# A change to a kernel

A Trainium2 kernel in raw Bass. Each change is traced through the code before it is run; then its result is given, and at the end why.

## The inputs

From the reference program:

~~~python
kernel_name = 'mk_xattn_ffn_d1_seqx_r4_b9a22c'
~~~

The reference program's inputs, by name, type and shape:

~~~text
x: float32 [4, 512, 512]
ctx_1024: float32 [4, 512, 256]
L0_xattn_Wq: float32 [512, 512]
L0_xattn_bq: float32 [512]
L0_xattn_Wk: float32 [256, 512]
L0_xattn_bk: float32 [512]
L0_xattn_Wv: float32 [256, 512]
L0_xattn_bv: float32 [512]
L0_xattn_Wkv_dca: float32 [256, 1024]
L0_xattn_bkv_dca: float32 [1024]
L0_xattn_qn_w: float32 [32]
L0_xattn_qn_b: float32 [32]
L0_xattn_kn_w: float32 [32]
L0_xattn_kn_b: float32 [32]
L0_xattn_kn_dca_w: float32 [32]
L0_xattn_kn_dca_b: float32 [32]
L0_xattn_Wo: float32 [512, 512]
L0_xattn_bo: float32 [512]
L0_ffn_lut: float32 [16]
L0_ffn_gate_idx: int32 [1376, 512]
L0_ffn_up_idx: int32 [1376, 512]
L0_ffn_down_idx: int32 [512, 1376]
~~~

## The kernel

This version passes the check below. Parts that the changes do not touch are left out, as marked.

~~~python
from contextlib import ExitStack
import concourse.bass as bass
from concourse import mybir
F32 = mybir.dt.float32
F16 = mybir.dt.float16
I32 = mybir.dt.int32
ALU = mybir.AluOpType
ACT = mybir.ActivationFunctionType
AX_X = mybir.AxisListType.X
AX_XY = mybir.AxisListType.XY
P = 128
B, S, D = 4, 512, 512
KD = 256
H, HD = 16, 32
DCA = 16
INTER = 1376
NLUT = 16
T = S // P
KQ, KC = D // P, KD // P
G = H * HD // P
HG = P // HD
NU = 2 * T
NQ = T * G
NS = 2 * NQ
NR = 2 * G * T
IT = -(-INTER // P)
LAST = INTER - (IT - 1) * P
WCOLS = 2 * KQ * INTER + IT * D
NCH = 3 * IT
NJ, NR4 = 4, 4
STAGES, EARLY = 4, 2
QK_SCALE = float(HD) ** -0.5
WS = 256.0
EPS_X, EPS_H = 1e-5, 1e-6
SQ = HD + 1
PARAMS = ("qw", "qb", "kw", "kb", "kw0", "kb0")
assert NJ * NR4 == NLUT and T == 4 and HG * HD == P
def block_at(it):
    return WCOLS if it == IT else it * (2 * KQ * P + D)
def gate_up_at(which, i, it):
    return block_at(it) + (which * KQ + i) * (P if it < IT - 1 else LAST)
def down_at(it):
    return block_at(it + 1) - D
CHUNKS = [span for it_ in range(IT) for span in (
    (block_at(it_), gate_up_at(1, 0, it_)), (gate_up_at(1, 0, it_), down_at(it_)), (down_at(it_), block_at(it_ + 1)))]
S_ONE = NU + 1
S_SHIFT = S_ONE + NS
S_TWO = S_SHIFT + 2
DOWN_PARTS = ((0, 2), (2, 4), (4, 6), (6, 8), (8, IT))
PIECES = ([(kind, it, half) for it in range(IT) for kind in ("gate", "up") for half in (0, 1)]
          + [("down", t, part) for t in range(T) for part in range(len(DOWN_PARTS))])
PER_SLOT = {2: 1, 3: 2, 4: 1, 5: 2, 6: 1, 7: 1, 8: 2}
PER_SLOT.update({S_ONE + m: 1 for m in range(NS)})
PER_SLOT.update({S_SHIFT: 4, S_SHIFT + 1: 2})
PER_SLOT.update({S_TWO + n_: 1 for n_ in range(G * T)})
FFN_FROM = {slot: sum(c for o, c in PER_SLOT.items() if o < slot) for slot in PER_SLOT}
assert sum(PER_SLOT.values()) == len(PIECES)
def pieces_in(slot):
    return PIECES[FFN_FROM[slot]:FFN_FROM[slot] + PER_SLOT[slot]] if slot in PER_SLOT else []
def slot_of(piece):
    return next(slot for slot in sorted(PER_SLOT) if piece in pieces_in(slot))
def later(slot, lag):
    return min(slot - (slot - S_ONE) % 2 + lag, S_SHIFT) if S_ONE <= slot < S_SHIFT else slot
TANH_AT = {it: later(slot_of(("gate", it, 1)), 1) for it in range(IT)}
USE_AT = {it: later(slot_of(("gate", it, 1)), 3) for it in range(IT)}
H_AT = {it: later(slot_of(("up", it, 1)), 3) for it in range(IT)}
H_AT[IT - 1] = S_SHIFT + 1
EVAC_AT = {t: slot_of(("down", t, len(DOWN_PARTS) - 1)) for t in range(T)}
LOOKUPS = {S_ONE + 2 * i + 1: 1 for i in range(NQ)}
LOOKUPS.update({S_SHIFT + 1: 1})
LOOKUPS.update({S_TWO + n_: 1 for n_ in range(G * T)})
LOOKUP_FROM = {slot: sum(c for o, c in LOOKUPS.items() if o < slot) for slot in LOOKUPS}
assert sum(LOOKUPS.values()) == NCH
def lookups_in(slot):
    return range(LOOKUP_FROM[slot], LOOKUP_FROM[slot] + LOOKUPS[slot]) if slot in LOOKUPS else ()
NORM_AT = {0: 0, 3: 1, 6: 2, 9: 3}
TURN_AT = {2: 0, 5: 1, 8: 2, 11: 3}
KEY_TILES = (1, 2, 3, 0)
def tile_of_unit(u):
    return u if u < T else KEY_TILES[u - T]
def nth(batch, per, k):
    base, ahead = batch
    return base * per + (ahead * per + k)
def xattn_ffn(nc, A, out):
    nc.disable_value_cache = True
    ctx = ExitStack()
    with ctx:
        def sb(name, shape, dt):
            return ctx.enter_context(nc.sbuf_tensor(name, shape, dt))
        wf_hi = sb("wf_hi", [P, WCOLS], F16)
        wf_lo = sb("wf_lo", [P, WCOLS], F16)
# ... lines 92 to 119 left out
        def cut(n):
            a = at[0]
            at[0] += n
            assert at[0] <= words, at[0]
            return arena[:, a:a + n]
        def tiles16(n):
            return [cut(n * S // 2).bitcast(F16).rearrange("p (k s) -> p k s", k=n) for _ in range(2)]
# ... lines 127 to 132 left out
        v_sb = cut(T * D).rearrange("p (t n) -> p t n", t=T)
        ctx_raw = arena[:, a_v:a_v + KC * S]
        a_p = at[0]
        probs = [cut(HG * S).rearrange("p (j s) -> p j s", j=HG) for _ in range(2)]
# ... lines 137 to 167 left out
        at[0] = a_xT2
        st_d = cut(KC * 2 * D).rearrange("p (k n) -> p k n", k=KC)
        assert at[0] <= a_aug
        at[0] = a_xT2
        st_o = cut(G * D)
        x_first = [xs[0], xs[1], x2[:, 0, :], x2[:, 1, :]]
        at[0] = a_x
        wide = lambda: cut(NR4 * 256).bitcast(F16)
        oh_late = [wide() for _ in range(2)]
        l_rep = [wide() for _ in range(2)]
        l_oh = [wide() for _ in range(2)] + oh_late
        ctx_first = cut(KC * S)
        assert at[0] <= a_s
        at[0] = a_s
        sum_q = cut(KQ * H).rearrange("p (k h) -> p k h", k=KQ)
        sum_b, sum_k = cut(H), cut(KC * H)
        sum_d = cut(KC * H).rearrange("p (k h) -> p k h", k=KC)
        sel_b = cut(4)
        bvm, bvd = cut(G), cut(G)
        st_b = cut(D)
        st_ln = cut(len(PARAMS) * HD).rearrange("p (n d) -> p n d", d=HD)
        sel_ln = cut(len(PARAMS) * HD).rearrange("p (n d) -> p n d", d=HD)
        STEP = block_at(1)
        c_at = WCOLS - D
        i_at = c_at - STAGES * 2 * STEP
        l_idx = [wf_lo[:, i_at + i * 2 * STEP:i_at + (i + 1) * 2 * STEP].bitcast(I32) for i in range(STAGES)]
        l_c = [wf_lo[:, c_at + i * P:c_at + (i + 1) * P].rearrange("p (q k) -> p q k", q=NJ) for i in range(2)]
        l_small = wf_lo[:, c_at + 2 * P:WCOLS].bitcast(F32)
        eye4, eye4b = l_small[:, 0:32], l_small[:, 32:64]
        lut_w, lut_l, l_j = (l_small[:, 64 + 4 * i:68 + 4 * i] for i in range(3))
        lut_h = l_small[:, 76:78].bitcast(F16)
        assert i_at >= 0
        ps = ctx.enter_context(nc.psum_tensor("ps", [P, 8, 512], F32))
        SC, VB, TB, AB, FB = 0, 0, 2, 4, 6
        XB = AB + 1
        LB2 = (TB, TB + 1, FB, FB + 1)
        LB0 = (VB, VB + 1, TB, TB + 1)
        ps16 = lambda bank: ps[:, bank, :].bitcast(F16)
        pair_bank = lambda m: SC + 2 * (m % 3)
        proj_bank = lambda u, first: AB + (u % 4 if first else (u + 1) % 2)
        names = """wq_in0 wq_in1 wq_in2 wq_in3 wk_in wv_in wd_in wo_in bias_in ln_in bv_in lut_in idx_in0 idx_in1 idx_in2 idx_in3
            idx_16 rep_in0 rep_in1
            ident_set eye_set caug_zero ind_set selb_set sel_set pat_set pool_chain dve_chain lut_ready j_set pick_set par_set bvs_set
            wq_sum wq_cent wq_hi wq_lo wk_sum wk_cent wk_hi wk_lo wv_hi wv_lo wd_sum wd_cent wd_hi wd_lo wo_hi wo_lo
            b_sum b_cent b_hi b_lo
            sq_eps oh_set oh_used l_out
            x_in0 x_in1 x_in2 x_in3 ctx_in res_in0 res_in1 res_in2 res_in3 out_stored0 out_stored1 out_stored2 out_stored3
            cT_hi cT_lo c0_zero c0_set
            stat1 mean1 var1 rstd1 xn1 ps1 hi1 lo1 st1 xt1 stat2 mean2 var2 rstd2 xn2 ps2 hi2 lo2 st2 xt2
            proj_done v_done v_evac sq_set hsum_set hrstd_set qn_set tr_ps tr_hi tr_lo
            S_done max_set S_exp dca_max sd_set ed_set den_set ln_set shift_set c_hi c_set aug_ps aug_set
            ST_done probs_set pv_done aT_hi aT_lo wo_done x2_set
            gate_done up_done tanh_set gate_used h_set h_hi h_lo down_done down_evac""".split() + [f"idx_out{it}" for it in range(IT)]
        s = {n: ctx.enter_context(nc.semaphore(n)) for n in names}
        heads = lambda a: a.rearrange("p (h d) -> p h d", d=HD)
        rows = lambda it: P if it < IT - 1 else LAST
        row = lambda name, lo, hi: A[name][lo:hi].rearrange("(o n) -> o n", o=1)
        idx16 = nc.dram_tensor("idx16", (P, WCOLS), F16, kind="Internal").ap()
        block = ctx.enter_context(nc.Block())
        @block.sync
        def _(sp):
            def load_x(t, src, dst):
                sp.dma_start(dst, src).then_inc(s[f"x_in{t}"], 16)
            flat = A["x"].rearrange("b s n -> (b s n)")
            flat_out = out.rearrange("b s n -> (b s n)")
            tile_of = lambda a, first: a[bass.ds(first, P * D)].rearrange("(p n) -> p n", n=D)
            xaddr = lambda base, ahead, t: base * (S * D) + (ahead * (S * D) + t * (P * D))
            def load_idx(it):
                if it >= STAGES:
                    sp.wait_ge(s["idx_16"], it - STAGES + 1)
                m = rows(it)
                gate_up = A["idx"][:, 0:2 * KQ * INTER].rearrange("p (i n) -> p i n", i=2 * KQ)[:, :, it * P:it * P + m]
                down = A["idx"][:, 2 * KQ * INTER + it * D:2 * KQ * INTER + (it + 1) * D]
                dst = l_idx[it % STAGES]
                sp.dma_start(dst[:, 0:2 * KQ * m].rearrange("p (i n) -> p i n", i=2 * KQ), gate_up).then_inc(s[f"idx_in{it % STAGES}"], 16)
                sp.dma_start(dst[:, 2 * KQ * m:2 * KQ * m + D], down).then_inc(s[f"idx_in{it % STAGES}"], 16)
            def store_idx(it):
                cols = slice(block_at(it), block_at(it + 1))
                sp.wait_ge(s["idx_16"], it + 1)
                sp.dma_start(idx16[:, cols], wf_hi[:, cols]).then_inc(s[f"idx_out{it}"], 16)
                if it + STAGES < IT:
                    load_idx(it + STAGES)
            def load_rep(c):
                lo, hi = CHUNKS[c]
                if c % 3 == 0:
                    sp.wait_ge(s[f"idx_out{c // 3}"], 16)
                if c >= 2:
                    sp.wait_ge(s["oh_set"], NJ * (c - 1))
                src = idx16[:, lo:hi].rearrange("(g k) n -> k g n", g=NR4)
                for r in range(NR4):
                    dst = l_rep[c % 2][r * 32:(r + 1) * 32, 0:NR4 * (hi - lo)].rearrange("p (g n) -> p g n", g=NR4)
                    sp.dma_start(dst, src).then_inc(s[f"rep_in{c % 2}"], 16)
# ... lines 260 to 268 left out
            sp.dma_start(st_kv[1].rearrange("p (k n) -> p k n", k=KC), by_chunk("Wv")).then_inc(s["wv_in"], 16)
            sp.dma_start(ctx_first.rearrange("p (k n) -> p k n", k=KC),
                         A["ctxT"][0].rearrange("(k p) n -> p k n", p=P)).then_inc(s["ctx_in"], 16)
            sp.dma_start(st_d, by_chunk("Wkv_dca")).then_inc(s["wd_in"], 16)
# ... lines 273 to 284 left out
            def staged(kind, t, bt):
                sp.wait_ge(s[f"hi{kind}"], (nth(bt, T, t + 1)))
                sp.wait_ge(s[f"st{kind}"], (nth((bt[0], bt[1] - 1) if kind == 1 else bt, T, t + 1)))
            def turn(kind, t):
                st, dst = (x_st, xT) if kind == 1 else (x2_st, xT2)
                for i in range(2):
                    sp.dma_start_transpose(dst[i][:, :, t * P:(t + 1) * P], st[i][t]).then_inc(s[f"xt{kind}"], 16)
# ... lines 292 to 304 left out
            def residual_row(b):
                return A["x"][bass.ds(b, 1)].rearrange("a (t p) n -> p (a t) n", p=P)
            def load_residual(t, src):
                sp.dma_start(x2[:, t, :], src[:, t, :]).then_inc(s[f"res_in{t}"], 16)
            sp.wait_ge(s["oh_used"], NJ * NCH)
            first = residual_row(0)
            for t in range(T):
                load_residual(t, first)
            def load_context(b, done):
                sp.wait_ge(s["pv_done"], done)
                sp.dma_start(ctx_raw.rearrange("p (k n) -> p k n", k=KC),
                             A["ctxT"][bass.ds(b, 1)].rearrange("a (k p) n -> p (a k) n", p=P)).then_inc(s["ctx_in"], 16)
            load_context(1, G * T)
            def store(f, t):
                dst = tile_of(flat_out, (xaddr(f, 0, t)))
                sp.wait_ge(s["down_evac"], (f * T + (t + 1)))
                sp.dma_start(dst, x2[:, t, :]).then_inc(s[f"out_stored{t}"], 16)
            def replace(f, t, src):
                store(f, t)
                sp.wait_ge(s[f"out_stored{t}"], f * 16 + 16)
                load_residual(t, src)
# ... lines 326 to 355 left out
        def _(pool):
            n = [0]
            turns = [0]
            def take_wait():
                turns[0] = turns[0] % 4 + 1
                pool.tensor_tensor(idle[:, turns[0]:turns[0] + 1], mhalf[:, 0:1], mhalf[:, 0:1], ALU.mult)
            def link(ins):
                n[0] += 1
                ins.then_inc(s["pool_chain"], 1)
                pool.wait_ge(s["pool_chain"], n[0])
# ... lines 366 to 394 left out
            def convert(it):
                lo, hi = block_at(it), block_at(it + 1)
                pool.wait_ge(s[f"idx_in{it % STAGES}"], 32 * (it // STAGES + 1))
                pool.tensor_copy(wf_hi[:, lo:hi], l_idx[it % STAGES][:, 0:hi - lo]).then_inc(s["idx_16"], 1)
            def lookup_constants():
                pool.wait_ge(s["lut_in"], 16 * NR4)
                link(pool.tensor_scalar(lut_w, lut_w, WS, 0.0, ALU.mult, ALU.add))
                link(pool.tensor_scalar(lut_h, lut_w, 1.0, 0.0, ALU.mult, ALU.add))
                link(pool.tensor_tensor(lut_l, lut_w, lut_h, ALU.subtract))
                eyes = eye4.unsqueeze(1).to_broadcast([P, NJ, 32])
                pool.tensor_tensor(l_c[0], eyes, lut_h.unsqueeze(2).to_broadcast([P, NJ, 32]), ALU.mult)
                pool.tensor_tensor(l_c[1], eyes, lut_l.unsqueeze(2).to_broadcast([P, NJ, 32]), ALU.mult).then_inc(s["lut_ready"], 1)
            def shift_patterns():
                pool.wait_ge(s["ind_set"], 1)
                pool.tensor_copy(patT[:, 1, :, :], ind[:, :, 0:1].to_broadcast([P, G, P]))
                pool.tensor_copy(patT[:, 0, :, 0:DCA], ind[:, :, 1:2].to_broadcast([P, G, DCA]))
                pool.tensor_copy(patT[:, 0, :, DCA:P], ind[:, :, 0:1].to_broadcast([P, G, P - DCA])).then_inc(s["pat_set"], 1)
            def split_h(f, it):
                m = rows(it)
                pool.wait_ge(s["h_set"], nth(f, IT, it + 1))
                take_wait()
                pool.tensor_scalar(hT[0][0:m, it, :], sg[it % 2][0:m, :], 1.0, 0.0, ALU.mult, ALU.add).then_inc(s["h_hi"], 1)
                pool.wait_ge(s["h_hi"], nth(f, IT, it + 1))
                pool.tensor_tensor(hT[1][0:m, it, :], sg[it % 2][0:m, :], hT[0][0:m, it, :], ALU.subtract).then_inc(s["h_lo"], 1)
            def norm(kind, t, bt):
                i = t % 2
                pool.wait_ge(s[f"var{kind}"], nth(bt, T, t + 1))
                pool.tensor_tensor(xrstd[:, kind - 1, i:i + 1], xvar[:, kind - 1, i:i + 1], mhalf[:, 0:1],
                                   ALU.pow).then_inc(s[f"rstd{kind}"], 1)
            def values_low():
                pool.wait_ge(s["wv_hi"], 1)
                link(pool.tensor_scalar(st_kv[1], st_kv[1], WS, 0.0, ALU.mult, ALU.add))
                pool.tensor_tensor(wv[1][:, :, :].rearrange("p k n -> p (k n)"), st_kv[1],
                                   wv[0][:, :, :].rearrange("p k n -> p (k n)"), ALU.subtract).then_inc(s["wv_lo"], 1)
# ... lines 429 to 441 left out
            def tail(b):
                for t in range(T):
                    norm(2, t, b)
            def core(a, before, between, nxt, prev):
                def rstd(u):
                    pool.wait_ge(s["hsum_set"], nth(a, NU, u + 1))
                    if u >= 2:
                        pool.wait_ge(s["qn_set"], nth(a, NU, u - 1))
                    pool.tensor_tensor(hrstd[:, u % 2, :], hvar[:, u % 2, :], mhalf[:, :], ALU.pow).then_inc(s["hrstd_set"], 1)
                rstd(0)
                if prev is None:
                    norm(1, 3, a)
                else:
                    rstd(1)
                    tail(prev)
                for u in range(NU + 1):
                    before(u)
                    if u + 1 < NU and (u or prev is None):
                        rstd(u + 1)
                    if u == 2:
# ... lines 462 to 466 left out
                for n_ in range(G * T):
                    if nxt is not None and n_ in NORM_AT:
                        norm(1, NORM_AT[n_], nxt)
                    before(S_TWO + n_)
# ... lines 471 to 478 left out
            def prepare(slot):
                if 4 <= slot < 4 + EARLY:
                    convert(slot - 4)
                if slot == S_ONE + 2:
                    shift_patterns()
                if S_ONE <= slot < S_ONE + IT - EARLY:
                    convert(EARLY + slot - S_ONE)
            core((0, 0), nothing, prepare, (0, 1), None)
            def ffn_of(f):
                def between(slot):
                    for it in range(IT):
                        if H_AT[it] == slot:
                            split_h(f, it)
                return between
# ... lines 493 to 499 left out
        def _(act):
# ... lines 501 to 504 left out
            def lookup_out(c):
                lo, hi = CHUNKS[c]
                act.wait_ge(s["oh_used"], NJ * (c + 1))
                if lo < i_at <= hi - 1 or (c == 0 and i_at == 0):
                    act.wait_ge(s["idx_16"], IT)
                act.activation(wf_hi[:, lo:hi], ps[:, FB, 0:hi - lo], ACT.Copy)
                act.activation(wf_lo[:, lo:hi], ps[:, FB + 1, 0:hi - lo], ACT.Copy).then_inc(s["l_out"], 1)
            def tanh(f, it):
                m = rows(it)
                act.wait_ge(s["gate_done"], nth(f, IT, it + 1))
                if it >= 2:
                    act.wait_ge(s["h_lo"], nth(f, IT, it - 1))
                act.activation(sg[it % 2][0:m, :], ps[0:m, FB, :], ACT.Tanh, scale=0.5 / WS).then_inc(s["tanh_set"], 1)
            def turn(kind, t, bank):
                act.wait_ge(s[f"ps{kind}"], t + 1)
                act.activation((xT if kind == 1 else xT2)[0][:, :, t * P:(t + 1) * P],
                               ps[:, bank, :].rearrange("p (k s) -> p k s", k=KQ), ACT.Copy).then_inc(s[f"hi{kind}"], 1)
            def stage(kind, t, bt):
                act.wait_ge(s[f"xn{kind}"], nth(bt, T, t + 1))
                src, st = (xs[t % 2], x_st) if kind == 1 else (ln2[t], x2_st)
                act.activation(st[0][t], src, ACT.Copy).then_inc(s[f"hi{kind}"], 1)
            def context_hi(bt, raw):
                act.wait_ge(s["ctx_in"], nth(bt, 16, 16))
                act.activation(cT[0].rearrange("p k s -> p (k s)"), raw, ACT.Copy).then_inc(s["cT_hi"], 1)
            def tail(b):
                for t in range(T):
                    stage(2, t, b)
            def square(a, u, first):
                act.wait_ge(s["proj_done"], nth(a, NU, u + 1))
                if u >= 2:
                    act.wait_ge(s["hsum_set"], nth(a, NU, u - 1))
                act.activation(sqs[u % 2][:, :, 0:HD], heads(ps[:, proj_bank(u, first), :]), ACT.Square, scale=float(HD) ** -0.5).then_inc(s["sq_set"], 1)
            def core(a, between, nxt, prev):
                def values(t):
                    act.wait_ge(s["v_done"], nth(a, T, t + 1))
                    act.activation(v_sb[:, KEY_TILES[t], :], ps[:, VB + t % 2, :], ACT.Copy, scale=1.0 / WS).then_inc(s["v_evac"], 1)
                def rescale(u):
                    t, dst = tile_of_unit(u), (qT if u < T else kT)[0]
                    act.wait_ge(s["tr_ps"], nth(a, NU, u + 1))
                    if u >= 2:
                        act.wait_ge(s["tr_lo"], nth(a, NU, u - 1))
                    src = ps[:, TB + u % 2, :].rearrange("p (g s) -> p g s", g=G)
                    y = ys[u % 2].rearrange("p (g s) -> p g s", g=G)
                    parts = [(0, P, 0 if u < T else 2)] if u < T or t else [(0, DCA, 4), (DCA, P, 2)]
                    for lo, hi, w in parts:
                        act.activation(y[:, :, lo:hi], src[:, :, lo:hi], ACT.Identity, scale=par[:, w:w + 1], bias=par[:, w + 1:w + 2])
                    for lo, hi, w in parts:
                        last = act.activation(dst[:, :, t * P + lo:t * P + hi], src[:, :, lo:hi], ACT.Identity,
                                              scale=par[:, w:w + 1], bias=par[:, w + 1:w + 2])
                    last.then_inc(s["tr_hi"], 1)
                if prev is not None:
                    square(a, 0, False)
                    square(a, 1, False)
                    tail(prev)
                context_hi(a, ctx_first if prev is None else ctx_raw)
                if prev is None:
                    act.wait_ge(s["par_set"], 1)
                    act.wait_ge(s["bvs_set"], 1)
                for u in range(NU + 1):
                    if 1 <= u < NU - 1:
                        square(a, u + 1, prev is None)
                    if T <= u + 1 < NU:
                        values(u + 1 - T)
                    if u:
                        rescale(u - 1)
                    between(u)
                for m in range(NS):
                    t, p = divmod(m, H // 2)
                    act.wait_ge(s["max_set"], nth(a, NS, m + 1))
                    for j in range(2):
                        h = 2 * p + j
                        sc = ps[:, pair_bank(m) + j, DCA:S]
                        last = act.activation(sc, sc, ACT.Exp, bias=nmax[:, 0, t, h:h + 1], accum_out=den[:, 0, t, h:h + 1])
                    last.then_inc(s["S_exp"], 1)
                    if p == 3 and t:
                        dca_exp(a, t - 1)
                    between(S_ONE + m)
                dca_exp(a, T - 1)
                between(S_SHIFT)
                act.wait_ge(s["S_exp"], nth(a, NS, NS))
                act.activation(warm[:, :], sqs[0][:, 0, HD:SQ], ACT.Ln)
                act.wait_ge(s["den_set"], nth(a, T, T))
                dfl = den[:, :, :, :].rearrange("p a t h -> p (a t h)")
                act.activation(dfl, dfl, ACT.Ln).then_inc(s["ln_set"], 1)
                between(S_SHIFT + 1)
                def attn_hi(g):
                    act.wait_ge(s["pv_done"], nth(a, G * T, T * (g + 1)))
                    act.activation(aT[0][g], ps[:, AB, :], ACT.Identity, bias=bvs[:, g:g + 1]).then_inc(s["aT_hi"], 1)
                for n_ in range(G * T):
                    for p in range(2):
                        r = 2 * n_ + p
                        act.wait_ge(s["ST_done"], nth(a, NR, r + 1))
                        if p == 0 and n_ >= 2:
                            act.wait_ge(s["pv_done"], nth(a, G * T, n_ - 1))
                        bank = SC + 2 * p
                        act.activation(probs[n_ % 2][:, 2 * p:2 * p + 2, :], ps[:, bank:bank + 2, :], ACT.Exp).then_inc(s["probs_set"], 1)
                        if p == 0 and n_ and n_ % T == 0:
                            attn_hi(n_ // T - 1)
                    if nxt is not None and n_ in TURN_AT:
                        stage(1, TURN_AT[n_], nxt)
                    between(S_TWO + n_)
                attn_hi(G - 1)
            def dca_exp(a, t):
                act.wait_ge(s["sd_set"], nth(a, T, t + 1))
                part = sd[:, t * H:(t + 1) * H, :].rearrange("p r k -> p (r k)")
                act.activation(part, part, ACT.Exp).then_inc(s["ed_set"], 1)
            fl = lambda a: a[:, :, :].rearrange("p k n -> p (k n)")
            def query_hi(k):
                act.wait_ge(s["wq_cent"], k + 1)
                act.activation(wq[0][:, k, :], st_q[:, k, :], ACT.Copy, scale=WS).then_inc(s["wq_hi"], 1)
# ... lines 615 to 644 left out
            def ffn_of(f):
                def between(slot):
                    for it in range(IT):
                        if TANH_AT[it] == slot:
                            tanh(f, it)
                return between
# ... lines 651 to 658 left out
        def _(dve):
            n = [0]
            def take_wait():
                dve.memset(idle[:, 0:1], 0.0)
            def link(ins):
                n[0] += 1
                ins.then_inc(s["dve_chain"], 1)
                dve.wait_ge(s["dve_chain"], n[0])
# ... lines 667 to 678 left out
            def use_gate(f, it):
                m = rows(it)
                g = sg[it % 2][0:m, :]
                dve.wait_ge(s["tanh_set"], nth(f, IT, it + 1))
                dve.scalar_tensor_tensor(out=g, in0=g, scalar=1.0, in1=ps[0:m, FB, :], op0=ALU.add, op1=ALU.mult)\
                    .then_inc(s["gate_used"], 1)
            def use_up(f, it):
                m = rows(it)
                g = sg[it % 2][0:m, :]
                dve.wait_ge(s["gate_used"], nth(f, IT, it + 1))
                dve.wait_ge(s["up_done"], nth(f, IT, it + 1))
                dve.scalar_tensor_tensor(out=g, in0=g, scalar=0.5 / (WS * WS), in1=ps[0:m, FB + 1, :], op0=ALU.mult,
                                         op1=ALU.mult).then_inc(s["h_set"], 1)
            def use_down(f, t):
                dve.wait_ge(s["down_done"], nth(f, T, t + 1))
                dve.scalar_tensor_tensor(out=x2[:, t, :], in0=ps[:, FB + t % 2, :], scalar=1.0 / WS, in1=x2[:, t, :],
                                         op0=ALU.mult, op1=ALU.add).then_inc(s["down_evac"], 1)
            def moments(kind, t, bt, src):
                i, kk = t % 2, kind - 1
                if kind == 1:
                    dve.wait_ge(s[f"x_in{t}"], nth(bt, 16, 16))
                else:
                    dve.wait_ge(s["x2_set"], nth(bt, T, t + 1))
                if t >= 2:
                    dve.wait_ge(s[f"xn{kind}"], nth(bt, T, t - 1))
                dve.bn_stats(stat[:, kk, i, :], src).then_inc(s[f"stat{kind}"], 1)
                dve.wait_ge(s[f"stat{kind}"], nth(bt, T, t + 1))
                take_wait()
                dve.bn_aggr(mv[:, kk, i, :], stat[:, kk, i, :]).then_inc(s[f"mean{kind}"], 1)
                dve.wait_ge(s[f"mean{kind}"], nth(bt, T, t + 1))
                dve.tensor_scalar(xvar[:, kk, i:i + 1], mv[:, kk, i, 1:2], EPS_X, None, ALU.add).then_inc(s[f"var{kind}"], 1)
            def standardise(kind, t, bt, src, dst):
                i, kk = t % 2, kind - 1
                dve.wait_ge(s[f"rstd{kind}"], nth(bt, T, t + 1))
                dve.tensor_scalar(dst, src, mv[:, kk, i, 0:1], xrstd[:, kk, i:i + 1], ALU.subtract, ALU.mult)\
                   .then_inc(s[f"xn{kind}"], 1)
            def norm(kind, t, bt):
                src, dst = (xs[t % 2], xs[t % 2]) if kind == 1 else (x2[:, t, :], ln2[t])
                moments(kind, t, bt, src)
                standardise(kind, t, bt, src, dst)
            def stage(kind, t, bt):
                staged = (bt[0], bt[1] - 1) if kind == 1 else bt
                dve.wait_ge(s[f"hi{kind}"], nth(bt, T, t + 1))
                src, st = (xs[t % 2], x_st) if kind == 1 else (ln2[t], x2_st)
                dve.tensor_tensor(st[1][t], src, st[0][t], ALU.subtract).then_inc(s[f"st{kind}"], 1)
            def turn(kind, t, bt, bank):
                dve.wait_ge(s[f"hi{kind}"], nth(bt, T, t + 1))
                cols = slice(t * P, (t + 1) * P)
                x_ = xT if kind == 1 else xT2
                dve.tensor_tensor(x_[1][:, :, cols], ps[:, bank, :].rearrange("p (k s) -> p k s", k=KQ),
                                  x_[0][:, :, cols], ALU.subtract).then_inc(s[f"lo{kind}"], 1)
            def residual(t, bt):
                dve.wait_ge(s[f"res_in{t}"], nth(bt, 16, 16))
                dve.wait_ge(s["wo_done"], nth(bt, T, t + 1))
                dve.scalar_tensor_tensor(out=x2[:, t, :], in0=ps[:, VB + t % 2, :], scalar=1.0 / WS, in1=x2[:, t, :],
                                         op0=ALU.mult, op1=ALU.add).then_inc(s["x2_set"], 1)
            def context_lo(bt, raw):
                fc = lambda a_: a_.rearrange("p k s -> p (k s)")
                dve.wait_ge(s["cT_hi"], nth(bt, 1, 1))
                dve.tensor_tensor(fc(cT[1]), raw, fc(cT[0]), ALU.subtract).then_inc(s["cT_lo"], 1)
            def tail(b):
                for t in range(T):
                    residual(t, b)
                    norm(2, t, b)
            def variance(a, u):
                i = u % 2
                dve.wait_ge(s["sq_set"], nth(a, NU, u + 1))
                if u >= 2:
                    dve.wait_ge(s["hrstd_set"], nth(a, NU, u - 1))
                dve.tensor_reduce(hvar[:, i, :], sqs[i], AX_X, ALU.add).then_inc(s["hsum_set"], 1)
            def normalise(a, u, first):
                dve.wait_ge(s["hrstd_set"], nth(a, NU, u + 1))
                if u >= 2:
                    dve.wait_ge(s["tr_ps"], nth(a, NU, u - 1))
                dve.tensor_tensor(heads(qn[u % 2]), heads(ps[:, proj_bank(u, first), :]),
                                  hrstd[:, u % 2, :].unsqueeze(2).to_broadcast([P, H, HD]), ALU.mult).then_inc(s["qn_set"], 1)
            def core(a, between, nxt, prev):
                def low_half(u):
                    t = tile_of_unit(u)
                    cols = slice(t * P, (t + 1) * P)
                    dst = qT if u < T else kT
                    dve.wait_ge(s["tr_hi"], nth(a, NU, u + 1))
                    dve.tensor_tensor(dst[1][:, :, cols], ys[u % 2].rearrange("p (g s) -> p g s", g=G), dst[0][:, :, cols],
                                      ALU.subtract).then_inc(s["tr_lo"], 1)
                dca = lambda t: sd[:, t * H:(t + 1) * H, :]
                def dca_top(t):
                    if t < T - 1:
                        dve.wait_ge(s["max_set"], nth(a, NS, (t + 1) * H // 2))
                    else:
                        dve.wait_ge(s["max_set"], nth(a, NS, NS))
                    dve.tensor_reduce(nmax[:, 1, t, :], dca(t), AX_X, ALU.max, negate=True).then_inc(s["dca_max"], 1)
                def dca_shift(t):
                    dve.wait_ge(s["dca_max"], nth(a, T, t + 1))
                    dve.tensor_tensor(dca(t), dca(t), nmax[:, 1, t, :].unsqueeze(2).to_broadcast([P, H, DCA]), ALU.add).then_inc(s["sd_set"], 1)
                def dca_sum(t):
                    dve.wait_ge(s["ed_set"], nth(a, T, t + 1))
                    dve.tensor_reduce(den[:, 1, t, :], dca(t), AX_X, ALU.add).then_inc(s["den_set"], 1)
                if prev is not None:
                    variance(a, 0)
                    variance(a, 1)
                    for t in range(T):
                        residual(t, prev)
                        moments(2, t, prev, x2[:, t, :])
                        if t:
                            stage(2, t - 1, prev)
                        standardise(2, t, prev, x2[:, t, :], ln2[t])
                        if t < 2:
                            normalise(a, t, False)
                    stage(2, T - 1, prev)
                for u in range(NU + 1):
                    if 1 <= u < NU - 1:
                        variance(a, u + 1)
                    if (1 if prev is None else 2) <= u < NU:
                        normalise(a, u, prev is None)
                    if u:
                        low_half(u - 1)
                    between(u)
                    if u == 0:
                        context_lo(a, ctx_first if prev is None else ctx_raw)
                for m in range(NS):
                    t, p = divmod(m, H // 2)
                    dve.wait_ge(s["S_done"], nth(a, NS, m + 1))
                    sc = ps[:, pair_bank(m):pair_bank(m) + 2, :]
                    dve.tensor_reduce(nmax[:, 0, t, 2 * p:2 * p + 2], sc[:, :, DCA:S], AX_X, ALU.max, negate=True)
                    dve.tensor_copy(sd[:, t * H + 2 * p:t * H + 2 * p + 2, :], sc[:, :, 0:DCA]).then_inc(s["max_set"], 1)
                    if t and p == 0:
                        dca_top(t - 1)
                    if t and p == 1:
                        dca_shift(t - 1)
                    if t and p == 5:
                        dca_sum(t - 1)
                    between(S_ONE + m)
                dca_top(T - 1)
                dca_shift(T - 1)
                dca_sum(T - 1)
                between(S_SHIFT)
                dve.wait_ge(s["ln_set"], nth(a, 1, 1))
                fs = lambda a_: a_[:, :, :, :].rearrange("p a t h -> p (a t h)")
                by_row = lambda a_, w: a_[:, w, :, :].rearrange("p t (g j) -> p t j g", j=HG)
                dve.tensor_tensor(fs(shift), fs(nmax), fs(den), ALU.subtract).then_inc(s["shift_set"], 1)
                for w in range(2):
                    last = dve.tensor_tensor(caug[:, :, :, 0:G, w, 0], by_row(nmax, w), by_row(den, w), ALU.subtract)
                last.then_inc(s["c_hi"], 1)
                dve.wait_ge(s["shift_set"], nth(a, 1, 1))
                dve.wait_ge(s["c_hi"], nth(a, 1, 1))
                for w in range(2):
                    last = dve.tensor_tensor(caug[:, :, :, 0:G, w, 1], by_row(shift, w), caug[:, :, :, 0:G, w, 0], ALU.subtract)
                last.then_inc(s["c_set"], 1)
                dve.wait_ge(s["aug_ps"], nth(a, 1, 1))
                dve.tensor_copy(caugT, ps16(XB)[:, 0:S]).then_inc(s["aug_set"], 1)
                between(S_SHIFT + 1)
                def attn_lo(g):
                    dve.wait_ge(s["aT_hi"], nth(a, G, g + 1))
                    dve.scalar_tensor_tensor(out=aT[1][g], in0=ps[:, AB, :], scalar=bvs[:, g:g + 1], in1=aT[0][g],
                                             op0=ALU.add, op1=ALU.subtract).then_inc(s["aT_lo"], 1)
                for n_ in range(G * T):
                    if n_ and n_ % T == 0:
                        attn_lo(n_ // T - 1)
                    if nxt is not None:
                        if n_ in NORM_AT:
                            norm(1, NORM_AT[n_], nxt)
# ... lines 840 to 844 left out
            def low(dst, src, hi):
                return dve.scalar_tensor_tensor(out=dst, in0=src, scalar=WS, in1=hi, op0=ALU.mult, op1=ALU.subtract)
# ... lines 847 to 856 left out
            def query_sums(k):
                dve.wait_ge(s[f"wq_in{k}"], 16)
                dve.tensor_reduce(sum_q[:, k, :], heads(st_q[:, k, :]), AX_X, ALU.add).then_inc(s["wq_sum"], 1)
            def query_centre(k):
                dve.wait_ge(s["wq_sum"], k + 1)
                dve.scalar_tensor_tensor(out=heads(st_q[:, k, :]), in0=spread(sum_q[:, k, :]), scalar=-1.0 / HD, in1=heads(st_q[:, k, :]),
                                         op0=ALU.mult, op1=ALU.add).then_inc(s["wq_cent"], 1)
            def query_low(k):
                dve.wait_ge(s["wq_hi"], k + 1)
                low(wq[1][:, k, :], st_q[:, k, :], wq[0][:, k, :]).then_inc(s["wq_lo"], 1)
            first = (0, 0)
            moments(1, 0, first, x_first[0])
            query_sums(0)
            standardise(1, 0, first, x_first[0], x_first[0])
            query_centre(0)
            query_sums(1)
            moments(1, 1, first, x_first[1])
            query_centre(1)
            query_low(0)
            query_sums(2)
            standardise(1, 1, first, x_first[1], x_first[1])
            query_centre(2)
            query_low(1)
            turn(1, 0, first, LB0[0])
            query_sums(3)
            dve.wait_ge(s["bias_in"], 16 * 7)
# ... lines 883 to 887 left out
            query_low(2)
            turn(1, 1, first, LB0[1])
            query_low(3)
            dve.wait_ge(s["b_hi"], 1)
# ... lines 892 to 894 left out
            key = st_kv[0].rearrange("p (h d) -> p h d", d=HD)
            moments(1, 2, first, x_first[2])
            variance(first, 0)
            standardise(1, 2, first, x_first[2], x_first[2])
            dve.wait_ge(s["wk_in"], 16)
            dve.tensor_reduce(sum_k, key, AX_X, ALU.add).then_inc(s["wk_sum"], 1)
            moments(1, 3, first, x_first[3])
            variance(first, 1)
            turn(1, 2, first, LB0[2])
            dve.wait_ge(s["wk_sum"], 1)
            dve.scalar_tensor_tensor(out=key, in0=spread(sum_k), scalar=-1.0 / HD, in1=key, op0=ALU.mult, op1=ALU.add).then_inc(s["wk_cent"], 1)
            standardise(1, 3, first, x_first[3], x_first[3])
            normalise(first, 0, True)
            dve.wait_ge(s["ln_in"], 16 * len(PARAMS))
            dve.wait_ge(s["eye_set"], 2)
# ... lines 910 to 912 left out
            dve.tensor_scalar(par[:, 0:2], par[:, 0:2], QK_SCALE, None, ALU.mult).then_inc(s["par_set"], 1)
            turn(1, 3, first, LB0[3])
            dve.wait_ge(s["wk_hi"], 1)
            low(fl(wk[1]), st_kv[0], fl(wk[0])).then_inc(s["wk_lo"], 1)
            dve.wait_ge(s["caug_zero"], 1)
            def prepare(slot):
# ... lines 919 to 937 left out
                for c in lookups_in(slot):
                    one_hot(c)
            core(first, prepare, (0, 1), None)
            def ffn_of(f):
                def between(slot):
                    for it in range(IT):
                        if USE_AT[it] == slot:
                            use_gate(f, it)
                        if H_AT[it] == slot:
                            use_up(f, it)
                    for t in range(T):
                        if EVAC_AT[t] == slot:
                            use_down(f, t)
                return between
# ... lines 952 to 963 left out
        def _(pe):
            pe.wait_ge(s["ident_set"], 3)
            def product(dst, terms, first=True, stop=True):
                todo = []
                for lhs, rhs in terms:
                    if isinstance(lhs, list):
                        todo += [(lhs[0], rhs[0]), (lhs[0], rhs[1]), (lhs[1], rhs[0])]
                    else:
                        todo.append((lhs, rhs))
                for i, (l, r) in enumerate(todo):
                    last = pe.matmul(dst, l, r, start=(first and i == 0), stop=(stop and i == len(todo) - 1))
                return last
            both = lambda f: [f(0), f(1)]
            def ffn(f, piece, last_batch=False):
                wf = (wf_hi, wf_lo)
                kind, a, part = piece
                if kind == "down":
                    lo, hi = DOWN_PARTS[part]
                    if a == 0:
                        pe.wait_ge(s["h_lo"], nth(f, IT, hi))
                    if part == 0:
                        if a == 0:
                            pe.wait_ge(s["gate_used"], nth(f, IT, IT))
                        elif a == 1:
                            pe.wait_ge(s["h_set"], nth(f, IT, IT))
                        else:
                            pe.wait_ge(s["down_evac"], nth(f, T, a - 1))
                    last = product(ps[:, FB + a % 2, :],
                                   [(both(lambda a_: hT[a_][0:rows(i), i, a * P:(a + 1) * P]),
                                     both(lambda a_: wf[a_][0:rows(i), down_at(i):down_at(i) + D])) for i in range(lo, hi)],
                                   lo == 0, hi == IT)
                    if hi == IT:
                        last.then_inc(s["down_done"], 1)
                    return
                m = rows(a)
                o, used, done = (0, "gate_used", "gate_done") if kind == "gate" else (1, "h_set", "up_done")
                if a == 0 and kind == "gate" and part == 0:
                    if last_batch:
                        pe.wait_ge(s["lo2"], T)
                    else:
                        pe.wait_ge(s["xt2"], nth(f, 32 * T, 32 * T))
                if a and part == 0:
                    pe.wait_ge(s[used], nth(f, IT, a))
                last = product(ps[0:m, FB + o, :],
                               [(both(lambda a_: wf[a_][:, gate_up_at(o, i, a):gate_up_at(o, i, a) + m]),
                                 both(lambda a_: xT2[a_][:, i, :])) for i in range(2 * part, 2 * part + 2)], part == 0, part == 1)
                if part:
                    last.then_inc(s[done], 1)
            def look_up(c):
                lo, hi = CHUNKS[c]
                w = hi - lo
                pe.wait_ge(*((s["l_out"], c) if c else (s["lut_ready"], 1)))
                for q in range(NJ):
                    pe.wait_ge(s["oh_set"], NJ * c + q + 1)
                    for a_ in range(2):
                        for g in range(NR4):
                            last = pe.matmul(ps[g * 32:(g + 1) * 32, FB + a_, 0:w], l_c[a_][:, q, :], l_oh[q][:, g * w:(g + 1) * w],
                                             start=(q == 0), stop=(q == NJ - 1), tile_position=(0, g * 32))
                    last.then_inc(s["oh_used"], 1)
            def turn(kind, t, bt, bank, src):
                pe.wait_ge(s[f"xn{kind}"], nth(bt, T, t + 1))
                for k in range(KQ):
                    last = pe.transpose(ps[:, bank, k * P:(k + 1) * P], src[:, k * P:(k + 1) * P], ident[:, :])
                last.then_inc(s[f"ps{kind}"], 1)
            def tail(b):
                pe.wait_ge(s["aT_lo"], nth(b, G, G))
                for t in range(T):
                    if t >= 2:
                        pe.wait_ge(s["x2_set"], nth(b, T, t - 1))
                    product(ps[:, VB + t % 2, :],
                            [(both(lambda a_: aT[a_][g][:, t * P:(t + 1) * P]), both(lambda a_: wo[a_][:, g, :])) for g in range(G)]
                            + [(sel["o"][:, :], b16[:, :])]).then_inc(s["wo_done"], 1)
            def core(a, between, nxt, prev):
                def project(u):
                    t = tile_of_unit(u)
                    cols = slice(t * P, (t + 1) * P)
                    if prev is None:
                        if u >= 4:
                            pe.wait_ge(s["qn_set"], nth(a, NU, u - 3))
                    elif u >= 2:
                        pe.wait_ge(s["qn_set"], nth(a, NU, u - 1))
                    elif u == 1:
                        pe.wait_ge(s["aT_lo"], nth(prev, G, G))
                    if u < T:
                        pe.wait_ge(*((s["lo1"], t + 1) if prev is None else (s["xt1"], nth(a, 32 * T, 0))))
                        for i in range(KQ):
                            if prev is None and u == 0:
                                pe.wait_ge(s["wq_lo"], i + 1)
                            product(ps[:, proj_bank(u, prev is None), :], [(both(lambda a_: xT[a_][:, i, cols]), both(lambda a_: wq[a_][:, i, :]))], i == 0, False)
                        if prev is None and u == 0:
                            pe.wait_ge(s["b_lo"], 2)
                            pe.wait_ge(s["sel_set"], 1)
                        product(ps[:, proj_bank(u, prev is None), :], [(sel["q"][:, :], b16[:, :])], False, True).then_inc(s["proj_done"], 1)
                        return
                    i_ = u - T
                    if i_ == 0:
                        pe.wait_ge(s["cT_lo"], nth(a, 1, 1))
                        if prev is None:
                            pe.wait_ge(s["wk_lo"], 1)
                            pe.wait_ge(s["wv_lo"], 1)
                    if t == 0:
                        pe.wait_ge(s["c0_set"], nth(a, 1, 1))
                        if prev is None:
                            pe.wait_ge(s["wd_lo"], 1)
                        main, dca = c0["m"], c0["d"]
                        keys = [(both(lambda a_: main[a_][:, i, :]), both(lambda a_: wk[a_][:, i, :])) for i in range(KC)]
                        keys += [(both(lambda a_: dca[a_][:, i, :]), both(lambda a_: wd[a_][:, i, 0:D])) for i in range(KC)]
                        keys += [(sel["m"][:, :], b16[:, :]), (sel["d"][:, :], b16[:, :])]
                        vals = [(both(lambda a_: main[a_][:, i, :]), both(lambda a_: wv[a_][:, i, :])) for i in range(KC)]
                        vals += [(both(lambda a_: dca[a_][:, i, :]), both(lambda a_: wd[a_][:, i, D:2 * D])) for i in range(KC)]
                    else:
                        keys = [(both(lambda a_: cT[a_][:, i, cols]), both(lambda a_: wk[a_][:, i, :])) for i in range(KC)]
                        keys += [(sel["k"][:, :], b16[:, :])]
                        vals = [(both(lambda a_: cT[a_][:, i, cols]), both(lambda a_: wv[a_][:, i, :])) for i in range(KC)]
                    product(ps[:, proj_bank(u, prev is None), :], keys).then_inc(s["proj_done"], 1)
                    if i_ >= 2:
                        pe.wait_ge(s["v_evac"], nth(a, T, i_ - 1))
                    product(ps[:, VB + i_ % 2, :], vals).then_inc(s["v_done"], 1)
                def turn_heads(u):
                    pe.wait_ge(s["qn_set"], nth(a, NU, u + 1))
                    if u >= 2:
                        pe.wait_ge(s["tr_hi"], nth(a, NU, u - 1))
                    for g in range(G):
                        last = pe.transpose(ps[:, TB + u % 2, g * P:(g + 1) * P], qn[u % 2][:, g * P:(g + 1) * P], ident[:, :])
                    last.then_inc(s["tr_ps"], 1)
                project(0)
                project(1)
                if prev is None:
                    turn(1, 2, a, LB0[2], x_first[2])
                else:
                    tail(prev)
                for u in range(NU + 1):
                    if 1 <= u < NU - 1:
                        project(u + 1)
                    if u == 1 and prev is None:
                        turn(1, 3, a, LB0[3], x_first[3])
                    if u:
                        turn_heads(u - 1)
                    between(u)
                of_head = lambda j: slice(j * HD, (j + 1) * HD)
                def scores(m):
                    t, g = divmod(m // 2, G)
                    cols = slice(t * P, (t + 1) * P)
                    if m >= 2:
                        pe.wait_ge(s["S_exp"], nth(a, NS, m - 1))
                    for k, (x_, y_) in enumerate(((0, 0), (0, 1), (1, 0))):
                        for j in range(HG):
                            last = pe.matmul(ps[:, pair_bank(m + j // 2) + j % 2, :], qT[x_][of_head(j), g, cols], kT[y_][of_head(j), g, :],
                                             start=(k == 0), stop=(k == 2))
                            if k == 2 and j % 2:
                                last.then_inc(s["S_done"], 1)
                pe.wait_ge(s["tr_lo"], nth(a, NU, NU))
                pe.wait_ge(s["v_evac"], nth(a, T, T))
                for m in range(0, NS, 2):
                    scores(m)
                    between(S_ONE + m)
                    between(S_ONE + m + 1)
# ... lines 1121 to 1127 left out
                def scores_t(n_):
# ... lines 1129 to 1135 left out
                    if n_ == 0:
                        pe.wait_ge(s["aug_set"], nth(a, 1, 1))
                        if prev is None:
                            pe.wait_ge(s["pat_set"], 1)
                    for j in range(HG):
# ... lines 1141 to 1143 left out
                def weigh_values(n_):
                    g, kt = divmod(n_, T)
                    pe.wait_ge(s["probs_set"], nth(a, NR, 2 * n_ + 2))
                    if kt == 0 and g >= 1:
                        pe.wait_ge(s["aT_lo"], nth(a, G, g))
                    for j in range(HG):
                        h = g * HG + j
                        last = pe.matmul(ps[j * HD:(j + 1) * HD, AB, :], v_sb[:, kt, h * HD:(h + 1) * HD], probs[n_ % 2][:, j, :],
                                         start=(kt == 0), stop=(kt == T - 1), tile_position=(0, j * HD))
                    last.then_inc(s["pv_done"], 1)
# ... lines 1154 to 1162 left out
            def prepare(slot):
                for c in lookups_in(slot):
                    if c:
                        look_up(c - 1)
# ... lines 1167 to 1170 left out
            def ffn_of(f):
                def between(slot):
                    for piece in pieces_in(slot):
                        ffn(f, piece)
                return between
# ... lines 1176 to 1183 left out
def kernel(**inputs):
# ... lines 1185 to 1190 left out
    def give(name, a):
        a = np.ascontiguousarray(a)
        arrays[f"in_{name}"] = a
        args[name] = nc.dram_tensor(f"in_{name}", a.shape, mybir.dt.from_np(a.dtype), kind="ExternalInput").ap()
# ... lines 1195 to 1209 left out
    out = nc.dram_tensor("out", (B, S, D), F32, kind="ExternalOutput").ap()
# ... lines 1211 to 1214 left out
~~~

## The check

Each version is built for the chip and then run in the instruction-level simulator with its race detector on. The run must end, and the outputs must be finite and agree with the reference within bounds. A version can fail by a data race, a semaphore race, a deadlock, NaN or inf, wrong values, a read of memory that it has not written, or a refusal by the build. The simulator fills memory that was never written with NaN and refuses most reads of bytes that still belong to an earlier tile. The race detector takes semaphore waits and drains, with what follows from them, as order. Queue order serves between TensorE's matmuls and transposes, except in the row-tile case below; on another engine it does not order a compute instruction's write after an earlier compute instruction's read, whatever the distance. It also counts as data races, when nothing orders them, two engines on one PSUM bank and 32-partition quadrant, reads included; two matmuls from different row tiles of one tiling mode into one bank and quadrant; and two Pool instructions in which different Q7 cores both read or both write the same 16 partitions, the cores being counted from each operand's start partition. A wait on an engine's compute instruction covers its earlier compute instructions. Most reads of SBUF or PSUM bytes last written under another tensor's name are refused, padding included.

## Change 1, to the kernel above

~~~diff
--- before.py
+++ after.py
@@ -49,7 +49,7 @@
 DOWN_PARTS = ((0, 2), (2, 4), (4, 6), (6, 8), (8, IT))
 PIECES = ([(kind, it, half) for it in range(IT) for kind in ("gate", "up") for half in (0, 1)]
           + [("down", t, part) for t in range(T) for part in range(len(DOWN_PARTS))])
-PER_SLOT = {2: 1, 3: 2, 4: 1, 5: 2, 6: 1, 7: 1, 8: 2}
+PER_SLOT = {3: 2, 4: 2, 5: 2, 6: 1, 7: 1, 8: 2}
 PER_SLOT.update({S_ONE + m: 1 for m in range(NS)})
 PER_SLOT.update({S_SHIFT: 4, S_SHIFT + 1: 2})
 PER_SLOT.update({S_TWO + n_: 1 for n_ in range(G * T)})
@@ -204,7 +204,7 @@
         LB0 = (VB, VB + 1, TB, TB + 1)
         ps16 = lambda bank: ps[:, bank, :].bitcast(F16)
         pair_bank = lambda m: SC + 2 * (m % 3)
-        proj_bank = lambda u, first: AB + (u % 4 if first else (u + 1) % 2)
+        proj_bank = lambda u, first: AB + (u % 4 if first else (1, 0, 2, 3, 1, 0, 1, 0)[u])
         names = """wq_in0 wq_in1 wq_in2 wq_in3 wk_in wv_in wd_in wo_in bias_in ln_in bv_in lut_in idx_in0 idx_in1 idx_in2 idx_in3
             idx_16 rep_in0 rep_in1
             ident_set eye_set caug_zero ind_set selb_set sel_set pat_set pool_chain dve_chain lut_ready j_set pick_set par_set bvs_set
@@ -555,8 +555,9 @@
                 if prev is not None:
                     square(a, 0, False)
                     square(a, 1, False)
+                context_hi(a, ctx_first if prev is None else ctx_raw)
+                if prev is not None:
                     tail(prev)
-                context_hi(a, ctx_first if prev is None else ctx_raw)
                 if prev is None:
                     act.wait_ge(s["par_set"], 1)
                     act.wait_ge(s["bvs_set"], 1)
@@ -781,6 +782,8 @@
                         moments(2, t, prev, x2[:, t, :])
                         if t:
                             stage(2, t - 1, prev)
+                        else:
+                            context_lo(a, ctx_raw)
                         standardise(2, t, prev, x2[:, t, :], ln2[t])
                         if t < 2:
                             normalise(a, t, False)
@@ -793,8 +796,8 @@
                     if u:
                         low_half(u - 1)
                     between(u)
-                    if u == 0:
-                        context_lo(a, ctx_first if prev is None else ctx_raw)
+                    if u == 0 and prev is None:
+                        context_lo(a, ctx_first)
                 for m in range(NS):
                     t, p = divmod(m, H // 2)
                     dve.wait_ge(s["S_done"], nth(a, NS, m + 1))
@@ -1002,8 +1005,11 @@
                         pe.wait_ge(s["lo2"], T)
                     else:
                         pe.wait_ge(s["xt2"], nth(f, 32 * T, 32 * T))
-                if a and part == 0:
-                    pe.wait_ge(s[used], nth(f, IT, a))
+                if part == 0:
+                    if a:
+                        pe.wait_ge(s[used], nth(f, IT, a))
+                    elif not last_batch:
+                        pe.wait_ge(s["qn_set"], nth((f[0], f[1] + 1), NU, 3 + o))
                 last = product(ps[0:m, FB + o, :],
                                [(both(lambda a_: wf[a_][:, gate_up_at(o, i, a):gate_up_at(o, i, a) + m]),
                                  both(lambda a_: xT2[a_][:, i, :])) for i in range(2 * part, 2 * part + 2)], part == 0, part == 1)
@@ -1040,8 +1046,11 @@
                     if prev is None:
                         if u >= 4:
                             pe.wait_ge(s["qn_set"], nth(a, NU, u - 3))
+                    elif u >= 4:
+                        pe.wait_ge(s["qn_set"], nth(a, NU, u - 3 if u < 6 else u - 1))
                     elif u >= 2:
-                        pe.wait_ge(s["qn_set"], nth(a, NU, u - 1))
+                        if nth(prev, T, 0):
+                            pe.wait_ge(s["down_evac"], nth(prev, T, 0))
                     elif u == 1:
                         pe.wait_ge(s["aT_lo"], nth(prev, G, G))
                     if u < T:
~~~

### Trace

1. The hunks in order.
 - PER_SLOT: slot 2 loses its piece and slot 4 gains one. This touches FFN piece timing on banks 6 and 7.
 - proj_bank, later batches: offsets (1,0,2,3,1,0,1,0) give banks 5,4,6,7,5,4,5,4. The old banks were 5,4,5,4,5,4,5,4.
 - ACT core: `context_hi` moves before `tail(prev)`. This touches cT[0], ctx_raw, ctx_in, cT_hi.
 - DVE core: `context_lo(a, ctx_raw)` moves between `moments(2, 0)` and the first `standardise`. This touches cT[1], cT_lo.
 - DVE loop: the u == 0 call stays only for the first batch.
 - PE ffn: a == 0, part == 0 gains a wait on qn_set at 3 (gate) or 4 (up) of batch f+1.
 - PE project: u = 2, 3 wait on down_evac. u = 4, 5 wait on qn_set u-3. u = 6, 7 keep u-1.

2. Slot table. The old counts for slots 2 to 8 were 1+2+1+2+1+1+2 = 10. The new ones are 2+2+2+1+1+2 = 10, so the assert on len(PIECES) holds.
 - New contents: slot 3 holds gate 0 halves 0 and 1, and slot 4 holds up 0 halves 0 and 1. Slot 5 holds gate 1 as before.
 - `slot_of(("gate",0,1))` was 3 and is 3. `slot_of(("up",0,1))` was 4 and is 4.
 - `later` returns the slot unchanged below S_ONE. TANH_AT[0], USE_AT[0] and H_AT[0] therefore stay 3, 3 and 4, and the other engines' schedules do not shift.

3. Bank 5 and bank 4 reuse. u=0 writes 5, u=1 writes 4, u=4 writes 5, u=5 writes 4, u=6 writes 5, u=7 writes 4.
 - u=4 waits qn_set 1, so `normalise(0)` is done. It waited hrstd_set, which follows hsum_set and sq_set, so the ACT square of bank 5 is covered too.
 - u=5 waits 2 (unit 1), u=6 waits 5 (unit 4), u=7 waits 6 (unit 5). Each is exactly the previous tenant of its bank.

4. Does project(2) write bank 6 while the preceding FFN still reads it? In the core of batch p+1, prev is p, and FFN p-1 ran in core p. `nth(prev, T, 0)` is 4p.
 - For p=1 the value is 4: all four `use_down` reads of FFN 0. For p=2 it is 8.
 - Earlier tanh, gate and up reads of 6 and 7 precede the down products through gate_used and h_set.
 - DVE issues the last `use_down` at slot S_TWO+15 of its previous core. Nothing there needs project(2), so the wait is met.

5. For p=0 the wait is absent. Banks 6 and 7 were last used by the look-ups. ACT reads them: `act.activation(wf_hi[:, lo:hi], ps[:, FB, ...])`. What orders the final `lookup_out(32)` before project(2)? The removed qn_set 1 wait gave that order; does another still give it?
 - project(2) is issued at loop trip u=1, after `tail(prev)`. In tail, t=2 has `pe.wait_ge(s["x2_set"], nth(b, T, t - 1))`, which is x2_set 1.
 - The increment comes from DVE `residual(0, prev)`, and DVE issues `variance(a, 0)` and `variance(a, 1)` before it. These wait sq_set for units 0 and 1 of this batch.
 - Those squares come after ACT's look-up outputs, the last of which belongs between core 0 and core 1: `ffn_of` on ACT carries only tanh, and the other look-ups fill core 0. The call itself is in left-out lines.
 - The chain lookup_out, square, sq_set, variance, residual, x2_set, PE closes both banks.

6. Later readers of bank 6 (unit 2) are `square(2)` on ACT and `normalise(2)` on DVE. Is there an ACT against DVE read collision? The Trainium skill's PSUM page counts two engines reading one bank and quadrant as a collision. `normalise` waits hrstd_set, which Pool raises after hsum_set, which follows sq_set. The two reads are ordered.

7. The gate 0 write to bank 6 waits `nth((f[0], f[1]+1), NU, 3)`, i.e. normalise(2). The up 0 write to bank 7 waits 4, normalise(3). Since f is prev, f+1 is the running batch.
 - Can this hang? At trip u=3 PE has already run `turn_heads(2)`, which waits qn_set 3. At trip 4 `turn_heads(3)` waits 4. Both new waits are already met.
 - Had a piece stayed at slot 2, its wait for unit 2 would still have been reachable only through DVE. The moved slot avoids even that stall.
 - With last_batch no projections of a next batch exist, and the wait is skipped.

8. project(2) no longer waits directly on DVE's normalise(0).
 - DVE normalise(4) needs tr_ps 3 (`turn_heads(2)`, trip 3). project(6) at trip 5 waits qn_set 5. The chain is acyclic.
 - normalise(0) sits after residual(0), which needs, of the tail products, only the first.

9. `context_hi` before ACT's tail. ctx_in for batch a comes from `load_context`, which waits on the preceding core's pv_done. The first is printed as `load_context(1, G * T)`, ahead of the loop.
 - Later calls are in lines 326 to 355, left out. Their dependency is pv_done, met before any tail. If SP issued a staged turn of prev first, ACT would stall. The first call's position speaks against that, but the unseen lines do not settle it.

10. DVE: context_lo waits cT_hi. ACT raises it after squares 0 and 1, needing only proj_done 1 and 2 of the batch. These need PE project(0) and project(1), and the latter waits aT_lo, issued at the end of DVE's previous core. No instruction in that chain waits on `standardise(2, 0)`.
 - One call per core remains: prev None at u == 0, otherwise at t == 0. cT_lo counts match `nth(a, 1, 1)`.
 - mv and xrstd for the following standardise are untouched by the inserted subtract. Both its SBUF inputs start at partition 0.

11. Overwrites of cT. Its last readers were PE projections of batch a-1, and perhaps the context split whose c0_set PE awaited. ACT's square(1) waits for this batch's project(1), later in the PE queue, so cT[0] is free. DVE's variance gives the same for cT[1].
 - ctx_raw overlaps v_sb (both from a_v). The load waits pv_done, and the next v_sb write is `values`, which waits v_done. PE's first values product followed its cT_lo wait. Both sides stay ordered.
 - Could cT share arena words with aT, which PE's tail still reads? Formerly ACT's tail waits (xn2, after wo_done) put the cT write behind PE's tail, and that order is gone. The arena cuts for cT and aT are in left-out lines. Nothing printed shows such an overlap, so the point stays open without counting as a fault.

12. `if nth(prev, T, 0):` on a register expression would be a truth test. No printed line shows a refusal.

13. Weighing: no printed line gives a fault. The riskiest new access is project(2) and project(3) writing banks 6 and 7 in the second batch without qn_set. It is closed by `pe.wait_ge(s["x2_set"], nth(b, T, t - 1))` in tail, and afterwards by down_evac. Remaining doubt lies in unseen arena overlaps with cT and in the SP order. The forecast is a pass.

Verdict before the run: it passes the check (chance of passing: 77 in 100).

### Result

The version failed with a data race.

~~~text
PsumBankConflict: PSUM bank conflict (core 0): PE WRITE(ps) and the earlier DVE READ(ps) both use PSUM bank 0, partitions 0-31, and nothing orders them: the earlier instruction is DVE instruction #356 and engine PE is only synchronized with DVE instructions through #355.
Prior Instruction I-3030 : DVE TensorScalarPtr wait:S[wo_done]>=3 out=[dt.float32@arena_set+18208:[[26112, 128], [1, 512]]] in=[dt.float32@ps_set:[[4096, 128], [1, 512]], 0.00390625, dt.float32@arena_set+18208:[[26112, 128], [1, 512]]] op0=AluOpType.mult reverse0=False op1=AluOpType.add reverse1=False apply_transpose=False is_tensor_scalar_addr=False is_scalar_tensor_tensor=True is_tensor_tensor_scan=False negate_second_output=False  update:S[x2_set]++1
Current Instruction I-6300 :  PE Matmult out=[dt.float32@ps_set:[[4096, 128], [1, 512]]] in=[dt.float16@wv0_set:[[1024, 128], [1, 512]], dt.float16@arena_set+16576:[[52224, 128], [1, 128]]] start_tensor_calc=True stop_tensor_calc=False tile_size=(128, 128) tile_position=(0, 0) 
Prior Instruction Traceback:
  File 
~~~

## Trying a fix

The message pairs a PE write of bank 0, reading `wv0_set`, with DVE #356, whose `wo_done>=3` marks `residual(2, prev)` in the second batch. The write is the values product of `project(4)`, on `VB + 0`; the traceback is cut. Formerly `qn_set` 3 put it behind `normalise(2)`, after every residual. Change 1's `u - 3 if u < 6` asks only for `qn_set` 1, and `context_lo` now runs before `residual(1)`. `turn_heads(1)` adds `qn_set` 2, hence `normalise(1)`, #355, directly ahead of #356. `project(5)` has the same slip on bank 1 against `residual(3)`. A repair must order products 0 and 1 after `x2_set` 3 and 4. Placing it just before `vals` keeps the relaxed key projections; products 2 and 3 already follow through the PE queue and `v_evac`.

~~~diff
--- before.py
+++ after.py
@@ -1088,4 +1088,6 @@
                     if i_ >= 2:
                         pe.wait_ge(s["v_evac"], nth(a, T, i_ - 1))
+                    elif prev is not None:
+                        pe.wait_ge(s["x2_set"], nth(prev, T, T - 1 + i_))
                     product(ps[:, VB + i_ % 2, :], vals).then_inc(s["v_done"], 1)
                 def turn_heads(u):
~~~

The waits cover the residual reads of banks 0 and 1. They cannot close a cycle: all four tail products precede them in the PE queue, and the former `qn_set` 3 wait already required every residual. The counts 3 and 4 are offset by the batch through `nth`. What remains is a second fault in a later batch, most likely the unseen order of SP's context loads against `context_hi`; a pass is more likely. Chance of passing: 82 in 100.

The patched version passed the check.

The pass confirms that ordering `project(4)`'s values product after `residual(2)` cures the race, though the patched version was not run on a chip. "`project(5)` has the same slip" is false: `turn_heads(2)` waits for `qn_set` 3 first, so the wait for 4 is redundant. A `qn_set` 3 wait at the head of `project(4)` would also serve, holding back its key product too.

## Why change 1 failed

The deciding rule, from the check and the Trainium skill's PSUM page, is that two engines on one bank and quadrant need an order. Before the change, `project(4)` had it from `qn_set` 3 and from a `cT_lo` raised after all four residuals, among others. The page gives error 1004 and wrong reads on overlap, and a late `residual(2)` would read values instead of its product. A chip can be harmed, depending on timing (not run).

The trace in hindsight. Step 3 tested the weakened `qn_set` waits only against the previous tenants of banks 5 and 4: "Each is exactly the previous tenant of its bank." `project(4)` writes a second bank in the same call, `VB + i_ % 2`, and for `i_` below 2 that product has no wait of its own, only those at the head of the call.

Step 10 placed `context_lo` in the t == 0 trip but never asked which PE writes had leaned on its old place. Step 11 came near, with "the next v_sb write is `values`", yet followed the SBUF tile and not the bank it is copied from. Listing the DVE readers of banks 0 and 1 for each product gives `residual`. It also shows the difference between the two products: `turn_heads(2)` stands after `project(4)` but before `project(5)`, so only the first is exposed.

Step 5's ordering chain through `x2_set` 1 stands for banks 6 and 7, but it covers only `residual(0)`, so step 13's pass did not follow.

To carry over. When a wait is lowered or a producer is moved earlier, list every PSUM bank that the code after the wait reads or writes, not only the bank being reassigned, and find for each the wait, direct or through a chain, that still covers its last access by another engine.
